# A change to a kernel

A Trainium2 kernel in Tile for eight cores. Each change is traced through the code before it is run; then its result is given, and at the end why.

## The inputs

From the reference program:

~~~python
kernel_name = 'mk_decoder_postln_d1_seqx_r8_f8d048'
~~~

The reference program's inputs, by name, type and shape, before any split over the cores:

~~~text
x: bfloat16 [32, 56, 128]
ctx_1024: bfloat16 [32, 1500, 128]
L0_attn_Wq: bfloat16 [128, 128]
L0_attn_Wk: bfloat16 [128, 128]
L0_attn_Wv: bfloat16 [128, 128]
L0_attn_Wo: bfloat16 [128, 128]
L0_attn_Ww1: bfloat16 [128, 8]
L0_attn_Ww2: bfloat16 [8, 128]
L0_attn_Wb: bfloat16 [128, 16]
L0_attn_Wf: bfloat16 [128, 16]
L0_attn_delta: bfloat16 [16]
L0_xattn_Wq: bfloat16 [128, 128]
L0_xattn_bq: bfloat16 [128]
L0_xattn_Wk: bfloat16 [128, 128]
L0_xattn_bk: bfloat16 [128]
L0_xattn_Wv: bfloat16 [128, 128]
L0_xattn_bv: bfloat16 [128]
L0_ffn_ln1_g: bfloat16 [128]
L0_ffn_ln1_b: bfloat16 [128]
L0_ffn_w_qkv: bfloat16 [128, 384]
L0_ffn_b_qkv: bfloat16 [384]
L0_ffn_w_o: bfloat16 [128, 128]
L0_ffn_b_o: bfloat16 [128]
L0_ffn_ln2_g: bfloat16 [128]
L0_ffn_ln2_b: bfloat16 [128]
L0_ffn_gate_w: bfloat16 [128, 8]
L0_ffn_gate_b: bfloat16 [8]
L0_ffn_W1: bfloat16 [8, 128, 512]
L0_ffn_b1: bfloat16 [8, 512]
L0_ffn_W2: bfloat16 [8, 512, 128]
L0_ffn_b2: bfloat16 [8, 128]
~~~

## The kernel

This version passes the check below. Parts that the changes do not touch are left out, as marked.

~~~python
import contextlib
import numpy as np
import ml_dtypes
from concourse import mybir
BF = mybir.dt.bfloat16
F32 = mybir.dt.float32
AF = mybir.ActivationFunctionType
ALU = mybir.AluOpType
AX = mybir.AxisListType
NB = 4
S = 56
D = 128
H = 16
HD = 8
NK = 1500
KC = 12
E = 8
DFF = 512
BIG = -30000.0
SCALE_HD = HD ** -0.5
EPS = 1e-5
def input_shard_spec():
    c8 = ("core_a", "core_b", "hbm")
    return {"x": (c8, None, None), "ctx_1024": (c8, None, None)}
# ... lines 25 to 37 left out
    bd = (head[:, None] == head[None, :]).astype(float)
# ... lines 39 to 59 left out
    for pp in range(2):
# ... lines 61 to 75 left out
def kernel(tc, ins, outs):
    nc = tc.nc
    out = outs[0]
    V, A, G, T = nc.vector, nc.scalar, nc.gpsimd, nc.tensor
    tabs = _consts()
    with contextlib.ExitStack() as st:
        sb = st.enter_context(tc.sbuf_pool(name="sb", bufs=1))
        ps = st.enter_context(tc.psum_pool(name="ps", bufs=7))
        pw_ = st.enter_context(tc.psum_pool(name="pw", bufs=1))
        def bank(shape, dt=F32, name="bk"):
            return ps.tile(shape, dt, name=name, tag="bank")
        def sbt(shape, dt, name):
            return sb.tile(shape, dt, name=name)
        A.preload_act_table_set("natural_log_exp_and_others")
        def load(shape, name, src, eng=nc.sync, dt=BF):
            t = sbt(shape, dt, name)
            eng.dma_start(out=t[:], in_=src)
            return t
        def row(key, n=None, lo=0):
            v = ins[key][:] if n is None else ins[key][lo:lo + n]
            return v.rearrange("(o h) -> o h", o=1)
        def col(key, lo=0, n=128):
            return ins[key][lo:lo + n].rearrange("(d o) -> d o", o=1)
# ... lines 99 to 103 left out
        Ww1 = load([128, 8], "Ww1", ins["L0_attn_Ww1"][:, :])
        Ww2 = load([8, 128], "Ww2", ins["L0_attn_Ww2"][:, :])
        Wb = load([128, 16], "Wb", ins["L0_attn_Wb"][:, :])
        Wk = load([128, 128], "Wk", ins["L0_attn_Wk"][:, :])
        Wq = load([128, 128], "Wq", ins["L0_attn_Wq"][:, :])
        Wf = load([128, 16], "Wf", ins["L0_attn_Wf"][:, :])
        dl = load([1, 16], "dl", row("L0_attn_delta"))
# ... lines 111 to 117 left out
        for pp in range(2):
# ... lines 119 to 136 left out
        def C(k):
            for i in range(2):
                if k in tabs[i][1]:
                    o, n = tabs[i][1][k]
                    return ct[i][:, o:o + n]
        ident = C("ident")
        ones = sbt([1, 128], BF, "ones")
        V.memset(ones[:], 1.0)
        onesf = sbt([1, 128], F32, "onesf")
        V.memset(onesf[:], 1.0)
# ... lines 147 to 149 left out
        V.memset(epsq[:], EPS * EPS)
        eps6 = sbt([128, 1], F32, "eps6")
        V.memset(eps6[:], 1e-6)
        with tc.manual_schedule(engines={mybir.EngineType.Pool, mybir.EngineType.DVE, mybir.EngineType.PE}):
            prall = [sbt([128, 16, 2, 8, 8], BF, "prall%d" % p) for p in range(2)]
            QS = [sbt([128, 6 * 128 + 8], BF, "QS%d" % p) for p in range(2)]
            QSv = [q[:, 0:768].rearrange("p (k b i a) -> p k b i a", k=6, b=2, i=8) for q in QS]
            Vbd = [sbt([128, 2, 8, 2, 9], BF, "Vbd%d" % p) for p in range(2)]
            P1 = [sbt([128, H, 64], BF, "P1%d" % p) for p in range(2)]
            for p in range(2):
                G.memset(prall[p][:, 9:16], 0.0)
            for p in range(2):
                V.memset(QS[p][:], 0.0)
            WbE = sbt([128, H, HD], BF, "WbE")
            G.tensor_copy(WbE[:], Wb[:].unsqueeze(2).broadcast_to([128, H, HD]))
            for p in range(2):
                G.memset(Vbd[p][:], 0.0)
                for u in range(2):
                    G.memset(Vbd[p][64 * u:64 * u + 64, :, :, u, 8:9], 1.0)
            Stf = [sbt([128, 2560], BF, "St%d" % p) for p in range(2)]
            Stv = [t[:, 0:9 * 256].rearrange("p (u s b a) -> p u s b a", u=9, s=16, b=2) for t in Stf]
            for p in range(2):
                V.tensor_copy(Stv[p][:, 0, 0:8].rearrange("p s b a -> p s (b a)"), C("vinit").unsqueeze(2).broadcast_to([128, 8, 16]))
            pxT = bank([128, 2, 128], F32, "pxT")
            xT = sbt([128, NB, 64], BF, "xT")
            for pp in range(2):
                T.matmul(pxT[:, pp, :], xn[:, pp, :], C("perm")[0:112], start=True, stop=True)
            V.tensor_copy(xT[:, 0:2].rearrange("p b c -> p (b c)"), pxT[:, 0])
            A.copy(xT[:, 2:4].rearrange("p b c -> p (b c)"), pxT[:, 1])
            pw1 = bank([8, 128], F32, "pw1")
            T.matmul(pw1[:], Ww1[:], C("ident"), start=True, stop=True)
            w1T = sbt([8, 128], BF, "w1T")
            A.copy(w1T[:], pw1[:])
            pw12 = bank([128, 128], F32, "pw12")
            T.matmul(pw12[:], w1T[:], Ww2[:], start=True, stop=True)
            W12 = sbt([128, 128], BF, "W12")
            V.tensor_copy(W12[:], pw12[:])
            lsb = sbt([128, 2, H], BF, "lsb")
            Rf = sbt([128, 2, H, 64], BF, "Rf")
            Lst = [[None, None], [None, None]]
            def logit_bank(pp, hh):
                L = bank([128, 8, 64], F32, "L")
                Lf = L[:].rearrange("p h j -> p (h j)")
                T.matmul(Lf, ident, C("causal").unsqueeze(1).broadcast_to([128, 8, 64]), start=True, stop=False, skip_group_check=True)
                T.matmul(Lf, C("onesblk"), Rf[:, pp, 8 * hh:8 * hh + 8, :].rearrange("p h j -> p (h j)"), start=False, stop=False, skip_group_check=True)
                Lst[pp][hh] = L
            def values(pp):
                pv = bank([128, 2, 128], F32, "pv")
                for e in range(2):
                    for u in range(2):
                        T.matmul(pv[64 * u:64 * u + 64, e, :], xT[:, 2 * pp + e, :], Wv[:], start=True, stop=True)
                for u in range(2):
                    A.copy(Vbd[pp][64 * u:64 * u + 64, :, :, u, 0:8],
                           pv[64 * u:64 * u + 64].rearrange("p b (k u d) -> p b k u d", u=2, d=8)[:, :, :, u, :])
            ctxT = [sbt([128, KC * 125], BF, "ctxT%d" % b) for b in range(NB)]
            Wqk = sbt([128, 128], BF, "Wqk")
            bqk = sbt([128, 1], F32, "bqk")
# ... lines 207 to 219 left out
            def ctx_unit(b, g0):
                p = bank([128, 4, 128], BF, "pc")
                for c in range(4):
                    T.transpose(p[:, c, 0:125], ctx[b][:, g0 + c, :], ident[0:125, 0:125])
                A.copy(ctxT[b][:, g0 * 125:(g0 + 4) * 125].rearrange("p (c k) -> p c k", k=125), p[:, :, 0:125])
            units = [(b, 4 * g) for b in range(NB) for g in range(3)]
            def background():
# ... lines 227 to 231 left out
                T.matmul(pWqk[:, 128:129], xWk[:], xbq[:], start=True, stop=True)
                A.copy(Wqk[:], pWqk[:, 0:128])
                A.mul(bqk[:], pWqk[:, 128:129], D ** -0.5)
                pWv = bank([128, 128], BF, "pWv")
                T.transpose(pWv[:], xWv[:], ident)
                A.copy(WvT[:], pWv[:])
                ctx_unit(*units.pop(0))
                yield
# ... lines 240 to 243 left out
                for pp in range(2):
                    ctx_unit(*units.pop(0))
                    for hh in range(2):
                        logit_bank(pp, hh)
                    yield
            def late_prep():
                with tc.issue_after(pool_mark[-1].ins):
                    G.memset(brow[:], 0.0)
                    for k in range(2):
                        G.memset(Wp[k][:], 0.0)
                        src = wqkv[:, 128 * k:128 * k + 128].rearrange("p (g i d) -> p g i d", g=4, d=8)
                        if k == 0:
                            G.tensor_scalar(out=Wp[k][:, :, :, 0:8], in0=src, scalar1=SCALE_HD, scalar2=None, op0=ALU.mult)
                        else:
                            G.tensor_copy(Wp[k][:, :, :, 0:8], src)
                    G.tensor_scalar(out=brow[:, :, :, 0:8], in0=bqkv[:].rearrange("p (g i d) -> p g i d", g=4, d=8), scalar1=SCALE_HD, scalar2=None, op0=ALU.mult)
                    for p in range(2):
                        G.memset(Vb3[p][:], 0.0)
                        for u in range(2):
                            G.memset(Vb3[p][64 * u:64 * u + 64, :, :, :, u, 8:9], 1.0)
                        G.memset(P3[p][:], 0.0)
                    G.tensor_copy(lng[:], lnp[:])
                    G.tensor_copy(identf[:], ident)
                    G.tensor_copy(gwf[:], gw[:])
                    G.tensor_copy(gbf[:], gb[:].unsqueeze(1).broadcast_to([112, 2, 8]))
                    G.tensor_copy(b1f[:], b1[:])
                yield
            def bias_prep():
                pb = bank([128, 4], F32, "pb")
                for g in range(4):
                    T.matmul(pb[:, g:g + 1], brow[:, g].rearrange("p i d -> p (i d)"), ones[:, 0:1], start=True, stop=True)
                A.copy(bq4[:], pb[:])
                pbo = bank([1, 128], F32, "pbo")
                T.matmul(pbo[:], bvc[:], w_o[:], start=True, stop=False)
                T.matmul(pbo[:], ones[:, 0:1], b_o[:], start=False, stop=True)
                A.copy(bor[:], pbo[:])
                yield
                pbb = bank([128, 128], F32, "pbb")
                T.matmul(pbb[:], onesf[:], bor[:], start=True, stop=True)
                A.copy(borb[:], pbb[:])
                yield
            warm_bank = pw_.tile([128, 512], F32, name="warm", tag="warm")
            def warm(t, reps=4):
                T.matmul(warm_bank[:, 0:128 * reps], C("bd"), t.unsqueeze(1).broadcast_to([128, reps, 128]), start=True, stop=True)
            def flip(PT, Pt, half):
                pT = bank([128, 4, 128], BF, "pT")
                for k in range(4):
                    h0 = 8 * half + 2 * k
                    T.transpose(pT[:, k, :], Pt[:, h0:h0 + 2, :].rearrange("p h j -> p (h j)"), ident)
                V.tensor_copy(PT[:, 4 * half:4 * half + 4], pT[:])
            def pv(pO, PT, Vb, half):
                for k in range(4 * half, 4 * half + 4):
                    for e in range(2):
                        T.matmul(pO[64 * e:64 * e + 64, k, :], PT[:, k, 64 * e:64 * e + 64],
                                 Vb[:, e, k].rearrange("p u d -> p (u d)"), start=True, stop=True)
            def ln_tiles(nm):
                return sbt([128, 6], F32, nm + "s"), sbt([128, 2], F32, nm + "m"), sbt([128, 2], F32, nm + "r")
            def rstd(o, mv, double=False):
                if double:
                    A.activation(o, mv[:, 1:2], AF.Ln, bias=epsq[:], scale=1.0 + EPS)
                else:
                    A.activation(o, mv[:, 1:2], AF.Ln, bias=eps5[:])
                A.activation(o, o, AF.Exp, scale=-0.5)
            def ln_apply(dst, r, m, rs, eng=None):
                (eng or V).tensor_scalar(out=dst, in0=r, scalar1=m, scalar2=rs, op0=ALU.subtract, op1=ALU.mult)
            x2 = sbt([128, 2, 128], F32, "x2")
            x3 = sbt([128, 2, 128], F32, "x3")
            xhi = sbt([128, 2, 128], BF, "xhi")
            xlo = sbt([128, 2, 128], BF, "xlo")
            h2T = sbt([128, 2, 112], BF, "h2T")
            h2Tf = sbt([128, 2, 112], F32, "h2Tf")
            last_pool, pool_mark = [None], []
            def stream(pp):
                n_ = lambda s: "%s_%d" % (s, pp)
                xTp = xT[:, 2 * pp:2 * pp + 2].rearrange("p b c -> p (b c)")
                fl = lambda t: t[:].rearrange("p b i a -> p (b i a)")
                wT = sbt([128, 2, 8, 8], BF, n_("wT"))
                bw = sbt([128, 2, 8, 8], BF, n_("bw"))
                qT = sbt([128, 2, 8, 8], BF, n_("qT"))
                sq = sbt([128, 128], BF, n_("sq"))
                zc = sbt([128, 128], F32, n_("zc"))
                ez = sbt([128, 128], F32, n_("ez"))
                li = sbt([128, 128], F32, n_("li"))
                pz = bank([128, 144], F32, "pz")
                T.matmul(pz[:, 0:128], WbE[:].rearrange("p h d -> p (h d)"), xTp, start=True, stop=True)
                pw = bank([128, 128], F32, "pw")
                T.matmul(pw[:], W12[:], xTp, start=True, stop=True)
                V.tensor_scalar(out=zc[:], in0=pz[:, 0:128], scalar1=-30.0, scalar2=None, op0=ALU.max)
                A.activation(sq[:], pw[:], AF.Square)
                V.tensor_copy(fl(wT), pw[:])
                yield
                pss = bank([128, 128], F32, "pss")
                T.matmul(pss[:], C("bd"), sq[:], start=True, stop=True)
                A.activation(ez[:], zc[:], AF.Exp, scale=-1.0)
                A.activation(ez[:], ez[:], AF.Ln, bias=1.0)
                A.activation(li[:], pss[:], AF.Ln, bias=eps6[:])
                pr = [sbt([128, 16, 2, 8], BF, n_("pr%d" % i)) for i in range(2)]
                tt = [sbt([128, 16, 2, 8], BF, n_("tt%d" % i)) for i in range(2)]
                def project(i):
                    n = 8 + i
                    wi = wT[:, :, i, :].unsqueeze(1).broadcast_to([128, n, 2, 8])
                    V.tensor_tensor(out=pr[i % 2][:, 0:n], in0=Stv[pp][:, i, 0:n], in1=wi, op=ALU.mult)
                    pd = bank([128, 16, 2, 8], F32, "pd")
                    T.matmul(pd[:, 0:n].rearrange("p s b a -> p (s b a)"), C("bd"), pr[i % 2][:, 0:n].rearrange("p s b a -> p (s b a)"), start=True, stop=True)
                    return pd
                pd = project(0)
                yield
                V.tensor_tensor(out=li[:], in0=li[:], in1=ez[:], op=ALU.add)
                A.activation(li[:], li[:], AF.Exp, scale=-1.0)
                pkq = bank([128, 2, 128], F32, "pkq")
                T.matmul(pkq[:, 0], Wk[:], xTp, start=True, stop=True)
                T.matmul(pkq[:, 1], Wq[:], xTp, start=True, stop=True)
                T.matmul(pz[:, 128:144], xTp, Wf[:], start=True, stop=False)
                T.matmul(pz[:, 128:144], ones[:], dl[:], start=False, stop=True)
                yield
                V.scalar_tensor_tensor(out=fl(bw), in0=pw[:], scalar=2.0, in1=li[:], op0=ALU.mult, op1=ALU.mult)
                A.copy(Stf[pp][:, 384:384 + 8 * 272].rearrange("p (j x) -> p j x", x=272)[:, :, 0:16].rearrange("p j (b a) -> p j b a", b=2),
                       pkq[:, 0].rearrange("p (b j a) -> p j b a", b=2, j=8))
                A.mul(fl(qT), pkq[:, 1], SCALE_HD)
                zf = pz[:, 128:144]
                az = sbt([128, 16], F32, n_("az"))
                A.activation(az[:], zf, AF.Abs)
                A.activation(az[:], az[:], AF.Exp, scale=-1.0)
                A.activation(az[:], az[:], AF.Ln, bias=1.0)
                yield
                for i in range(8):
                    n = 8 + i
                    cur, nxt = Stv[pp][:, i], Stv[pp][:, i + 1]
                    bi = bw[:, :, i, :].unsqueeze(1).broadcast_to([128, n, 2, 8])
                    qi = qT[:, :, i, :].unsqueeze(1).broadcast_to([128, n + 1, 2, 8])
                    V.tensor_tensor(out=tt[i % 2][:, 0:n], in0=pd[:, 0:n], in1=bi, op=ALU.mult)
                    yield
                    V.tensor_tensor(out=nxt[:, 0:n], in0=cur[:, 0:n], in1=tt[i % 2][:, 0:n], op=ALU.subtract)
                    yield
                    if i < 7:
                        pd = project(i + 1)
                    yield
                    if i == 0:
                        V.scalar_tensor_tensor(out=lsb[:, pp], in0=zf, scalar=0.0, in1=az[:], op0=ALU.min, op1=ALU.subtract)
                        G.tensor_tensor(out=Rf[:, pp], in0=lsb[:, pp, :].unsqueeze(2).broadcast_to([128, H, 64]),
                                        in1=C("ntri").unsqueeze(1).broadcast_to([128, H, 64]), op=ALU.mult)
                    last_pool[0] = (V if i >= 4 else G).tensor_tensor(out=prall[pp][:, 0:n + 1, :, i, :], in0=nxt[:, 0:n + 1], in1=qi, op=ALU.mult)
                    if i == 3:
                        pool_mark.append(last_pool[0])
                    if pp == 1:
                        next(bg, None)
                    yield
                fin = Stv[pp][:, 8]
                Ls = Lst[pp]
                Pe = sbt([128, 2, 8, 8], BF, n_("Pe"))
                A.copy(Pe[:], fin[:, 0:8].rearrange("p e b a -> p b a e"))
                yield
                pqt = bank([128, 2, 8, 8], F32, "pqt")
                for e in range(8):
                    T.matmul(pqt[:].rearrange("p b i a -> p (b i a)"), C("sel%d" % e), prall[pp][:, e].rearrange("p b i a -> p (b i a)"), start=(e == 0), stop=(e == 7))
                A.copy(QS[pp][:, 1:1 + 129 * 6].rearrange("p (k x) -> p k x", x=129)[:, :, 0:128].rearrange("p k (m a) -> p k m a", a=8)[:, :, :, 0],
                       pqt[:].rearrange("p b i a -> p a (b i)")[:, 1:7])
                PBD = sbt([128, 2, 5, H, 8], BF, n_("PBD"))
                for e in range(2):
                    V.tensor_tensor(out=PBD[:, e], in0=Pe[:, e, 1:6, :].unsqueeze(2).broadcast_to([128, 5, H, 8]),
                                    in1=C("bd").rearrange("p (h e) -> p h e", e=8).unsqueeze(1).broadcast_to([128, 5, H, 8]), op=ALU.mult)
                yield
                Kx = sbt([128, 2, H, 8, 6], BF, n_("Kx"))
                for e in range(2):
                    V.tensor_tensor(out=Kx[:, e], in0=fin[:, 8:16, e, 0:6].unsqueeze(1).broadcast_to([128, H, 8, 6]),
                                    in1=C("hm48").rearrange("p (h j a) -> p h j a", j=8, a=6), op=ALU.mult)
                def cross(kb):
                    for hh in range(2):
                        L4 = Ls[hh][:].rearrange("p h (j a) -> p h j a", a=8)
                        for e in range(2):
                            T.matmul(L4[64 * e:64 * e + 64, :, :, kb], QSv[pp][:, kb, e].rearrange("p i a -> p (i a)"), Kx[:, e, 8 * hh:8 * hh + 8, :, kb], start=False, stop=False, skip_group_check=True)
                def diag(a):
                    for hh in range(2):
                        L4 = Ls[hh][:].rearrange("p h (j a) -> p h j a", a=8)
                        T.matmul(L4[:, :, :, a], C("diag%d" % a), Sa[:, 8 * hh:8 * hh + 8, :], start=False, stop=False, skip_group_check=True)
                psa = bank([128, 8, H], F32, "psa")
                Sa = sbt([128, H, 8], BF, n_("Sa"))
                for kb in range(4, -1, -1):
                    na = 5 - kb
                    pR = bank([128, 2, 8, na], F32, "pR")
                    for e in range(2):
                        T.matmul(pR[:, e], PBD[:, e, kb].rearrange("p h e -> p (h e)"), QSv[pp][:, kb + 1, e, :, kb + 2:7], start=True, stop=True)
                    A.copy(QSv[pp][:, kb, :, :, kb + 2:7], pR[:])
                    if kb == 4:
                        for j in range(8):
                            T.matmul(psa[:, j, :], prall[pp][:, 8 + j].rearrange("p b i a -> p (b i a)"), C("hm"), start=True, stop=True)
                        A.copy(Sa[:], psa[:].rearrange("p j h -> p h j"))
                    elif kb == 3:
                        for a in range(3):
# ... lines 433 to 448 left out
                for hh in range(2):
                    L = Ls[hh]
# ... lines 451 to 459 left out
                PT = sbt([128, 8, 128], BF, n_("aPT"))
# ... lines 461 to 519 left out
                for c in range(3):
                    L = bank([128, 512], F32, "L2")
                    for e in range(2):
                        T.matmul(L[64 * e:64 * e + 64, 0:500], qk[:, e * 64:e * 64 + 64], ctxT[2 * pp + e][:, c * 500:c * 500 + 500], start=True, stop=True)
                    V.tensor_reduce(out=m3[:, c:c + 1], in_=L[:, 0:500], axis=AX.X, op=ALU.max, negate=False)
                    banks.append(L)
                V.tensor_reduce(out=m3[:, 3:4], in_=m3[:, 0:3], axis=AX.X, op=ALU.max, negate=True)
                yield
                PT2 = sbt([125, KC, 128], BF, n_("PT2"))
                for c in range(3):
                    if c == 1 and pp == 1:
                        yield
                    A.activation(P2[:, c * 500:c * 500 + 500], banks[c][:, 0:500], AF.Exp, bias=m3[:, 3:4], accum_out=s3[:, c:c + 1])
                    p = bank([125, 4, 128], BF, "pp2")
                    for u in range(4):
                        k = 4 * c + u
                        T.transpose(p[:, u, :], P2[:, k * 125:(k + 1) * 125], ident)
                    V.tensor_copy(PT2[:, 4 * c:4 * c + 4, :], p[:])
                rs2 = sbt([128, 1], F32, n_("rs2"))
                V.tensor_reduce(out=s3[:, 3:4], in_=s3[:, 0:3], axis=AX.X, op=ALU.add)
                V.reciprocal(rs2[:], s3[:, 3:4])
                if pp == 0:
                    yield
                pA = bank([128, 128], F32, "pA")
                for e in range(2):
                    for c in range(KC):
                        T.matmul(pA[:, 64 * e:64 * e + 64], ctx[2 * pp + e][:, c, :], PT2[:, c, 64 * e:64 * e + 64], start=(c == 0), stop=(c == KC - 1))
                AT = sbt([128, 128], BF, n_("AT"))
                V.tensor_copy(AT[:], pA[:])
                yield
                po2 = bank([128, 128], F32, "po2")
                T.matmul(po2[:], AT[:], WvT[:], start=True, stop=True)
                warm(AT[:], 2)
                r2 = sbt([128, 128], F32, n_("r2"))
                V.scalar_tensor_tensor(out=r2[:], in0=po2[:], scalar=rs2[:], in1=x1v[:], op0=ALU.mult, op1=ALU.add)
                yield
                s6, mv, rs = ln_tiles(n_("l2"))
# ... lines 557 to 575 left out
                for g in range(4):
                    T.matmul(pa[:, g, :], Wp[0][:, g].rearrange("p i d -> p (i d)"), hT[:], start=True, stop=True)
                V.tensor_tensor(out=q4[:], in0=pa[:], in1=bq4[:].unsqueeze(2).broadcast_to([128, 4, 128]), op=ALU.add)
                for g in range(4):
                    T.matmul(pc[:, g, :], Wp[1][:, g].rearrange("p i d -> p (i d)"), hT[:], start=True, stop=True)
                A.copy(k4[:], pc[:])
                ln_apply(x2[:, pp], r2[:], mv[:, 0:1], rs[:, 0:1])
                x2b = sbt([128, 128], F32, n_("x2b"))
                G.tensor_tensor(out=x2b[:], in0=x2[:, pp], in1=borb[:], op=ALU.add)
                yield
                nm3 = sbt([128, 4, 4], BF, n_("nm3"))
                P3v = P3[pp][:].rearrange("p (i g) j -> p i g j", i=4)
                Lb = [bank([128, 4, 64], F32, "L3") for i in range(4)]
                for g in range(4):
                    for i in range(4):
                        r0 = 32 * i
                        for e in range(2):
                            T.matmul(Lb[i][64 * e:64 * e + 64, g, :], q4[r0:r0 + 32, g, e * 64:e * 64 + 64], k4[r0:r0 + 32, g, e * 64:e * 64 + 64],
                                     start=(g == 0), stop=False, skip_group_check=True, tile_position=(r0, 64 * e))
                for i in range(4):
                    V.tensor_reduce(out=nm3[:, i], in_=Lb[i][:, :, 0:S], axis=AX.X, op=ALU.max, negate=True)
                    T.matmul(Lb[i][:], ident, nm3[:, i].unsqueeze(2).broadcast_to([128, 4, 64]), start=False, stop=True, skip_group_check=True)
                    A.activation(P3v[:, i, :, 0:S], Lb[i][:, :, 0:S], AF.Exp)
                    if i == 1:
                        yield
                yield
                pv3 = bank([128, 2, 128], F32, "pv")
                for e in range(2):
                    for u in range(2):
                        T.matmul(pv3[64 * u:64 * u + 64, e, :], hT[:, e * 64:e * 64 + 64], wqkv[:, 256:384], start=True, stop=True)
                for e in range(2):
                    for u in range(2):
                        A.copy(Vb3[pp][64 * u:64 * u + 64, e, :, :, u, 0:8],
                               pv3[64 * u:64 * u + 64, e].rearrange("p (k u i d) -> p u i k d", u=2, i=4, d=8)[:, u])
                PT = sbt([128, 8, 128], BF, n_("bPT"))
# ... lines 611 to 615 left out
                for half in range(2):
                    pv(pO, PT, Vb3[pp][:].rearrange("p b i k u d -> p b (i k) u d"), half)
                warm(PT[:, 7], 2)
                pO6 = pO[:].rearrange("p k (u d) -> p (k u) d", d=9)
                rc3 = sbt([128, H], F32, n_("rc3"))
# ... lines 621 to 641 left out
                rstd(rs[:, 0:1], mv)
                warm(o3T[:])
                warm(o3T[:])
                yield
                h2 = sbt([128, 128], F32, n_("h2"))
                ln_apply(h2[:], x3[:, pp], mv[:, 0:1], rs[:, 0:1])
                yield
                ptf = bank([128, 2, 64], F32, "ptf")
                T.transpose(ptf[:].rearrange("p e s -> p (e s)"), h2[:], identf[:])
                A.activation(h2T[:, pp].rearrange("p (e s) -> p e s", e=2), ptf[:, :, 0:S], AF.Identity, scale=lng[:, 2:3], bias=lng[:, 3:4])
                V.tensor_scalar(out=h2Tf[:, pp].rearrange("p (e s) -> p e s", e=2), in0=ptf[:, :, 0:S], scalar1=lng[:, 2:3], scalar2=lng[:, 3:4], op0=ALU.mult, op1=ALU.add)
                x23 = sbt([128, 128], F32, n_("x23"))
                G.tensor_tensor(out=x23[:], in0=x2[:, pp], in1=x3[:, pp], op=ALU.add)
                G.tensor_copy(xhi[:, pp], x23[:])
                G.tensor_tensor(out=xlo[:, pp], in0=x23[:], in1=xhi[:, pp], op=ALU.subtract)
                yield
            bg = background()
            live = [stream(0), stream(1)]
            def advance(rounds):
                for _ in range(rounds):
                    for s in list(live):
                        if next(s, True):
                            live.remove(s)
            advance(36)
        for _ in late_prep():
            pass
        with tc.manual_schedule(engines={mybir.EngineType.PE, mybir.EngineType.DVE, mybir.EngineType.Activation}):
            advance(8)
            bp = bias_prep()
            while live:
                advance(1)
                next(bp, None)
        h2Tv = h2T[:].rearrange("p a c -> p (a c)")
        h2Tr = h2Tf[:].rearrange("p a (c r) -> p r (a c)", r=2)
        W1v = W1[:].rearrange("p e (f c) -> p e c f", c=4)
        hids = [sbt([128, 4, 224], BF, "hid%d" % e) for e in range(E)]
        m8 = sbt([112, 2, 8], F32, "m8")
        lg = sbt([112, 2, 8], F32, "lg")
        dg = sbt([112, 2, 8], F32, "dg")
        kg = sbt([112, 2, 8], F32, "kg")
        sg = sbt([112, 2], F32, "sg")
        ew = sbt([112, 2, 8], F32, "ew")
        ewb = sbt([112, 2, 8], BF, "ewb")
        ewT = sbt([8, 2, 112], BF, "ewT")
        acc = sbt([112, 2, 128], F32, "acc")
        def first_layer(e, n_dve):
            for c2 in range(2):
                ph = bank([128, 2, 224], F32, "ph")
                for u in range(2):
                    T.matmul(ph[:, u, :], W1v[:, e, 2 * c2 + u, :], h2Tv, start=True, stop=True)
                for u in range(2):
                    c = 2 * c2 + u
                    if c < 4 - n_dve:
                        A.activation(hids[e][:, c, :], ph[:, u, :], AF.Relu, bias=b1f[:, e, c:c + 1])
                    else:
                        V.tensor_scalar(out=hids[e][:, c, :], in0=ph[:, u, :], scalar1=b1f[:, e, c:c + 1], scalar2=0.0, op0=ALU.add, op1=ALU.max)
        def second_layer(e, prev):
            po = (pw_ if e % 2 else ps).tile([112, 2, 128], F32, name="po", tag="warm" if e % 2 else "bank")
            hv = hids[e][:].rearrange("f c (p r) -> f c r p", r=2)
            for r in range(2):
                for c in range(4):
                    T.matmul(po[:, r, :], hv[:, c, r], W2[:, e, c, :], start=(c == 0), stop=(c == 3))
            for r in range(2):
                V.scalar_tensor_tensor(out=acc[:, r, :], in0=po[:, r, :], scalar=ew[:, r, e:e + 1], in1=prev[:, r, :], op0=ALU.mult, op1=ALU.add)
        with tc.manual_schedule(engines={mybir.EngineType.PE, mybir.EngineType.DVE, mybir.EngineType.Activation}):
            first_layer(0, 0)
            pg = bank([112, 2, 8], F32, "pg")
            for r in range(2):
                T.matmul(pg[:, r, :], h2Tr[:, r], gwf[:], start=True, stop=True)
            V.tensor_tensor(out=lg[:], in0=pg[:], in1=gbf[:], op=ALU.add)
            for r in range(2):
                V.max(out=m8[:, r, :], in_=lg[:, r, :])
            V.tensor_tensor(out=dg[:], in0=lg[:], in1=m8[:, :, 0:1].broadcast_to([112, 2, 8]), op=ALU.subtract)
            V.tensor_tensor(out=kg[:], in0=lg[:], in1=m8[:, :, 1:2].broadcast_to([112, 2, 8]), op=ALU.is_ge)
            A.activation(dg[:], dg[:], AF.Exp)
            first_layer(1, 2)
            V.tensor_tensor(out=dg[:], in0=dg[:], in1=kg[:], op=ALU.mult)
            V.tensor_reduce(out=sg[:], in_=dg[:], axis=AX.X, op=ALU.add)
            V.reciprocal(sg[:], sg[:])
            V.tensor_tensor(out=ew[:], in0=dg[:], in1=sg[:].unsqueeze(2).broadcast_to([112, 2, 8]), op=ALU.mult)
            V.tensor_copy(ewb[:], ew[:])
            pb2 = bank([112, 2, 128], F32, "pb2")
            for r in range(2):
                for pp in range(2):
                    for k, xx in enumerate((xhi, xlo)):
                        T.matmul(pb2[:, r, :], C("pr%d%d" % (pp, r)), xx[:, pp], start=(pp == 0 and k == 0 and r == 0), stop=False, skip_group_check=True)
            first_layer(2, 2)
            pe_ = bank([8, 2, 128], BF, "pe")
            for r in range(2):
                T.transpose(pe_[:, r, 0:112], ewb[:, r, :], ident[0:112, 0:112])
            V.tensor_copy(ewT[:], pe_[:, :, 0:112])
            first_layer(3, 1)
            for r in range(2):
                T.matmul(pb2[:, r, :], ewT[:, r], b2[:], start=False, stop=True, skip_group_check=True)
            A.copy(acc[:], pb2[:])
            second_layer(0, acc)
            for e in range(4, E):
                first_layer(e, 1 if e < 6 else 0)
                second_layer(e - 3, acc)
            for e in range(E - 3, E):
                second_layer(e, acc)
            yb = sbt([112, 2, 128], BF, "yb")
            s6 = sbt([112, 2, 6], F32, "s6")
            mv = sbt([112, 2, 2], F32, "mv")
# ... lines 746 to 748 left out
            for r in range(2):
                V.bn_aggr(out=mv[:, r], in_=s6[:, r])
            A.activation(rsf[:], mv[:, :, 1], AF.Ln, bias=eps5[0:112])
            A.activation(rsf[:], rsf[:], AF.Exp, scale=-0.5)
            for r in range(2):
                ln_apply(yb[:, r, :], acc[:, r], mv[:, r, 0:1], rsf[:, r:r + 1])
        every = sbt([112, 8, 256], BF, "every")
        with tc.collective(replica_groups=[list(range(8))], shared_outs=[every[:]], sems=1) as cc:
            (recv,) = cc.sems
            cc.remote_dma_broadcast_einops(every[:], yb[:].rearrange("p a d -> p (a d)"), remote_sem=recv, repeat="R p f -> S p R f")
# ... lines 759 to 762 left out
~~~

## The check

Each version is built for the chip and then run in the instruction-level simulator with its race detector on. The run must end, and the outputs must be finite and agree with the reference within bounds. A version can fail by a data race, a semaphore race, a deadlock, NaN or inf, wrong values, a read of memory that it has not written, or a refusal by the build. The simulator fills memory that was never written with NaN and refuses most reads of bytes that still belong to an earlier tile. Tile gives a tile its slot at its first write; tiles of one tag take their slots in the order in which the code first writes them, while other ready work may be reordered; a deadlock over slots is found when the kernel is built.

## Change 1, to the kernel above

~~~diff
--- before.py
+++ after.py
@@ -158,6 +158,7 @@
             P1 = [sbt([128, H, 64], BF, "P1%d" % p) for p in range(2)]
             for p in range(2):
                 G.memset(prall[p][:, 9:16], 0.0)
+                G.memset(prall[p][:, 0:9, :, :, 7].rearrange("p s b i -> p (s b) i"), 0.0)
             for p in range(2):
                 V.memset(QS[p][:], 0.0)
             WbE = sbt([128, H, HD], BF, "WbE")
@@ -170,20 +171,58 @@
             Stv = [t[:, 0:9 * 256].rearrange("p (u s b a) -> p u s b a", u=9, s=16, b=2) for t in Stf]
             for p in range(2):
                 V.tensor_copy(Stv[p][:, 0, 0:8].rearrange("p s b a -> p s (b a)"), C("vinit").unsqueeze(2).broadcast_to([128, 8, 16]))
+            pw1 = bank([8, 128], F32, "pw1")
+            T.matmul(pw1[:], Ww1[:], C("ident"), start=True, stop=True)
+            w1T = sbt([8, 128], BF, "w1T")
+            A.copy(w1T[:], pw1[:])
             pxT = bank([128, 2, 128], F32, "pxT")
             xT = sbt([128, NB, 64], BF, "xT")
             for pp in range(2):
                 T.matmul(pxT[:, pp, :], xn[:, pp, :], C("perm")[0:112], start=True, stop=True)
-            V.tensor_copy(xT[:, 0:2].rearrange("p b c -> p (b c)"), pxT[:, 0])
-            A.copy(xT[:, 2:4].rearrange("p b c -> p (b c)"), pxT[:, 1])
-            pw1 = bank([8, 128], F32, "pw1")
-            T.matmul(pw1[:], Ww1[:], C("ident"), start=True, stop=True)
-            w1T = sbt([8, 128], BF, "w1T")
-            A.copy(w1T[:], pw1[:])
+            V.tensor_copy(xT[:].rearrange("p b c -> p (b c)"), pxT[:].rearrange("p a c -> p (a c)"))
+            xTf = xT[:].rearrange("p b c -> p (b c)")
             pw12 = bank([128, 128], F32, "pw12")
             T.matmul(pw12[:], w1T[:], Ww2[:], start=True, stop=True)
             W12 = sbt([128, 128], BF, "W12")
-            V.tensor_copy(W12[:], pw12[:])
+            A.copy(W12[:], pw12[:])
+            pz = bank([128, 288], F32, "pz")
+            T.matmul(pz[:, 0:256], WbE[:].rearrange("p h d -> p (h d)"), xTf, start=True, stop=True)
+            pw = bank([128, 256], F32, "pw")
+            T.matmul(pw[:], W12[:], xTf, start=True, stop=True)
+            fl = lambda t: t[:].rearrange("p b i a -> p (b i a)")
+            wTa = sbt([128, NB, 8, 8], BF, "wT")
+            bwa = sbt([128, NB, 8, 8], BF, "bw")
+            qTa = sbt([128, NB, 8, 8], BF, "qT")
+            sq = sbt([128, 256], BF, "sq")
+            zc = sbt([128, 256], F32, "zc")
+            ez = sbt([128, 256], F32, "ez")
+            li = sbt([128, 256], F32, "li")
+            az = sbt([128, 32], F32, "az")
+            V.tensor_scalar(out=zc[:], in0=pz[:, 0:256], scalar1=-30.0, scalar2=None, op0=ALU.max)
+            A.activation(sq[:], pw[:], AF.Square)
+            A.activation(ez[:], zc[:], AF.Exp, scale=-1.0)
+            V.tensor_copy(fl(wTa), pw[:])
+            pss = bank([128, 256], F32, "pss")
+            T.matmul(pss[:], C("bd"), sq[:], start=True, stop=True)
+            V.tensor_scalar(out=ez[:], in0=ez[:], scalar1=1.0, scalar2=None, op0=ALU.add)
+            V.scalar_tensor_tensor(out=li[:], in0=pss[:], scalar=1e-6, in1=ez[:], op0=ALU.add, op1=ALU.mult)
+            A.activation(li[:], li[:], AF.Ln)
+            A.activation(li[:], li[:], AF.Exp, scale=-1.0)
+            pkq = bank([128, 2, 256], F32, "pkq")
+            T.matmul(pkq[:, 0], Wk[:], xTf, start=True, stop=True)
+            T.matmul(pkq[:, 1], Wq[:], xTf, start=True, stop=True)
+            for pp in range(2):
+                o = pz[:, 256 + 16 * pp:272 + 16 * pp]
+                T.matmul(o, xT[:, 2 * pp:2 * pp + 2].rearrange("p b c -> p (b c)"), Wf[:], start=True, stop=False)
+                T.matmul(o, ones[:], dl[:], start=False, stop=True)
+            for pp in range(2):
+                A.copy(Stf[pp][:, 384:384 + 8 * 272].rearrange("p (j x) -> p j x", x=272)[:, :, 0:16].rearrange("p j (b a) -> p j b a", b=2),
+                       pkq[:, 0, 128 * pp:128 * pp + 128].rearrange("p (b j a) -> p j b a", b=2, j=8))
+            A.mul(fl(qTa), pkq[:, 1], SCALE_HD)
+            zf = pz[:, 256:288]
+            A.activation(az[:], zf, AF.Abs)
+            A.activation(az[:], az[:], AF.Exp, scale=-1.0)
+            A.activation(az[:], az[:], AF.Ln, bias=1.0)
             lsb = sbt([128, 2, H], BF, "lsb")
             Rf = sbt([128, 2, H, 64], BF, "Rf")
             Lst = [[None, None], [None, None]]
@@ -247,7 +286,7 @@
                         logit_bank(pp, hh)
                     yield
             def late_prep():
-                with tc.issue_after(pool_mark[-1].ins):
+                with tc.issue_after(last_pool[0].ins):
                     G.memset(brow[:], 0.0)
                     for k in range(2):
                         G.memset(Wp[k][:], 0.0)
@@ -312,86 +351,48 @@
             xlo = sbt([128, 2, 128], BF, "xlo")
             h2T = sbt([128, 2, 112], BF, "h2T")
             h2Tf = sbt([128, 2, 112], F32, "h2Tf")
-            last_pool, pool_mark = [None], []
+            last_pool = [None]
             def stream(pp):
                 n_ = lambda s: "%s_%d" % (s, pp)
-                xTp = xT[:, 2 * pp:2 * pp + 2].rearrange("p b c -> p (b c)")
-                fl = lambda t: t[:].rearrange("p b i a -> p (b i a)")
-                wT = sbt([128, 2, 8, 8], BF, n_("wT"))
-                bw = sbt([128, 2, 8, 8], BF, n_("bw"))
-                qT = sbt([128, 2, 8, 8], BF, n_("qT"))
-                sq = sbt([128, 128], BF, n_("sq"))
-                zc = sbt([128, 128], F32, n_("zc"))
-                ez = sbt([128, 128], F32, n_("ez"))
-                li = sbt([128, 128], F32, n_("li"))
-                pz = bank([128, 144], F32, "pz")
-                T.matmul(pz[:, 0:128], WbE[:].rearrange("p h d -> p (h d)"), xTp, start=True, stop=True)
-                pw = bank([128, 128], F32, "pw")
-                T.matmul(pw[:], W12[:], xTp, start=True, stop=True)
-                V.tensor_scalar(out=zc[:], in0=pz[:, 0:128], scalar1=-30.0, scalar2=None, op0=ALU.max)
-                A.activation(sq[:], pw[:], AF.Square)
-                V.tensor_copy(fl(wT), pw[:])
-                yield
-                pss = bank([128, 128], F32, "pss")
-                T.matmul(pss[:], C("bd"), sq[:], start=True, stop=True)
-                A.activation(ez[:], zc[:], AF.Exp, scale=-1.0)
-                A.activation(ez[:], ez[:], AF.Ln, bias=1.0)
-                A.activation(li[:], pss[:], AF.Ln, bias=eps6[:])
-                pr = [sbt([128, 16, 2, 8], BF, n_("pr%d" % i)) for i in range(2)]
-                tt = [sbt([128, 16, 2, 8], BF, n_("tt%d" % i)) for i in range(2)]
+                wT, bw, qT = (t[:, 2 * pp:2 * pp + 2] for t in (wTa, bwa, qTa))
+                pr = [sbt([128, 16, 2, 7], BF, n_("pr%d" % i)) for i in range(2)]
+                tt = [sbt([128, 16, 2, 7], BF, n_("tt%d" % i)) for i in range(2)]
                 def project(i):
                     n = 8 + i
-                    wi = wT[:, :, i, :].unsqueeze(1).broadcast_to([128, n, 2, 8])
-                    V.tensor_tensor(out=pr[i % 2][:, 0:n], in0=Stv[pp][:, i, 0:n], in1=wi, op=ALU.mult)
-                    pd = bank([128, 16, 2, 8], F32, "pd")
+                    wi = wT[:, :, i, 0:7].unsqueeze(1).broadcast_to([128, n, 2, 7])
+                    V.tensor_tensor(out=pr[i % 2][:, 0:n], in0=Stv[pp][:, i, 0:n, :, 0:7], in1=wi, op=ALU.mult)
+                    pd = bank([128, 16, 2, 7], F32, "pd")
                     T.matmul(pd[:, 0:n].rearrange("p s b a -> p (s b a)"), C("bd"), pr[i % 2][:, 0:n].rearrange("p s b a -> p (s b a)"), start=True, stop=True)
                     return pd
                 pd = project(0)
-                yield
-                V.tensor_tensor(out=li[:], in0=li[:], in1=ez[:], op=ALU.add)
-                A.activation(li[:], li[:], AF.Exp, scale=-1.0)
-                pkq = bank([128, 2, 128], F32, "pkq")
-                T.matmul(pkq[:, 0], Wk[:], xTp, start=True, stop=True)
-                T.matmul(pkq[:, 1], Wq[:], xTp, start=True, stop=True)
-                T.matmul(pz[:, 128:144], xTp, Wf[:], start=True, stop=False)
-                T.matmul(pz[:, 128:144], ones[:], dl[:], start=False, stop=True)
-                yield
-                V.scalar_tensor_tensor(out=fl(bw), in0=pw[:], scalar=2.0, in1=li[:], op0=ALU.mult, op1=ALU.mult)
-                A.copy(Stf[pp][:, 384:384 + 8 * 272].rearrange("p (j x) -> p j x", x=272)[:, :, 0:16].rearrange("p j (b a) -> p j b a", b=2),
-                       pkq[:, 0].rearrange("p (b j a) -> p j b a", b=2, j=8))
-                A.mul(fl(qT), pkq[:, 1], SCALE_HD)
-                zf = pz[:, 128:144]
-                az = sbt([128, 16], F32, n_("az"))
-                A.activation(az[:], zf, AF.Abs)
-                A.activation(az[:], az[:], AF.Exp, scale=-1.0)
-                A.activation(az[:], az[:], AF.Ln, bias=1.0)
+                if pp == 1:
+                    V.scalar_tensor_tensor(out=fl(bwa), in0=pw[:], scalar=2.0, in1=li[:], op0=ALU.mult, op1=ALU.mult)
                 yield
                 for i in range(8):
                     n = 8 + i
                     cur, nxt = Stv[pp][:, i], Stv[pp][:, i + 1]
-                    bi = bw[:, :, i, :].unsqueeze(1).broadcast_to([128, n, 2, 8])
-                    qi = qT[:, :, i, :].unsqueeze(1).broadcast_to([128, n + 1, 2, 8])
+                    bi = bw[:, :, i, 0:7].unsqueeze(1).broadcast_to([128, n, 2, 7])
+                    qi = qT[:, :, i, 0:7].unsqueeze(1).broadcast_to([128, n + 1, 2, 7])
                     V.tensor_tensor(out=tt[i % 2][:, 0:n], in0=pd[:, 0:n], in1=bi, op=ALU.mult)
                     yield
-                    V.tensor_tensor(out=nxt[:, 0:n], in0=cur[:, 0:n], in1=tt[i % 2][:, 0:n], op=ALU.subtract)
+                    V.tensor_tensor(out=nxt[:, 0:n, :, 0:7], in0=cur[:, 0:n, :, 0:7], in1=tt[i % 2][:, 0:n], op=ALU.subtract)
                     yield
                     if i < 7:
                         pd = project(i + 1)
                     yield
                     if i == 0:
-                        V.scalar_tensor_tensor(out=lsb[:, pp], in0=zf, scalar=0.0, in1=az[:], op0=ALU.min, op1=ALU.subtract)
+                        if pp == 0:
+                            V.scalar_tensor_tensor(out=lsb[:].rearrange("p a h -> p (a h)"), in0=zf, scalar=0.0, in1=az[:], op0=ALU.min, op1=ALU.subtract)
                         G.tensor_tensor(out=Rf[:, pp], in0=lsb[:, pp, :].unsqueeze(2).broadcast_to([128, H, 64]),
                                         in1=C("ntri").unsqueeze(1).broadcast_to([128, H, 64]), op=ALU.mult)
-                    last_pool[0] = (V if i >= 4 else G).tensor_tensor(out=prall[pp][:, 0:n + 1, :, i, :], in0=nxt[:, 0:n + 1], in1=qi, op=ALU.mult)
-                    if i == 3:
-                        pool_mark.append(last_pool[0])
+                    (V if i >= 6 else G).tensor_tensor(out=prall[pp][:, 0:n + 1, :, i, 0:7], in0=nxt[:, 0:n + 1, :, 0:7], in1=qi, op=ALU.mult)
                     if pp == 1:
                         next(bg, None)
                     yield
                 fin = Stv[pp][:, 8]
                 Ls = Lst[pp]
-                Pe = sbt([128, 2, 8, 8], BF, n_("Pe"))
-                A.copy(Pe[:], fin[:, 0:8].rearrange("p e b a -> p b a e"))
+                Pe = sbt([128, 2, 5, 8], BF, n_("Pe"))
+                A.copy(Pe[:], fin[:, 0:8, :, 1:6].rearrange("p e b a -> p b a e"))
                 yield
                 pqt = bank([128, 2, 8, 8], F32, "pqt")
                 for e in range(8):
@@ -400,12 +401,12 @@
                        pqt[:].rearrange("p b i a -> p a (b i)")[:, 1:7])
                 PBD = sbt([128, 2, 5, H, 8], BF, n_("PBD"))
                 for e in range(2):
-                    V.tensor_tensor(out=PBD[:, e], in0=Pe[:, e, 1:6, :].unsqueeze(2).broadcast_to([128, 5, H, 8]),
+                    (G if e * pp else V).tensor_tensor(out=PBD[:, e], in0=Pe[:, e].unsqueeze(2).broadcast_to([128, 5, H, 8]),
                                     in1=C("bd").rearrange("p (h e) -> p h e", e=8).unsqueeze(1).broadcast_to([128, 5, H, 8]), op=ALU.mult)
                 yield
                 Kx = sbt([128, 2, H, 8, 6], BF, n_("Kx"))
                 for e in range(2):
-                    V.tensor_tensor(out=Kx[:, e], in0=fin[:, 8:16, e, 0:6].unsqueeze(1).broadcast_to([128, H, 8, 6]),
+                    last_pool[0] = (G if e * pp else V).tensor_tensor(out=Kx[:, e], in0=fin[:, 8:16, e, 0:6].unsqueeze(1).broadcast_to([128, H, 8, 6]),
                                     in1=C("hm48").rearrange("p (h j a) -> p h j a", j=8, a=6), op=ALU.mult)
                 def cross(kb):
                     for hh in range(2):
@@ -538,8 +539,7 @@
                 rs2 = sbt([128, 1], F32, n_("rs2"))
                 V.tensor_reduce(out=s3[:, 3:4], in_=s3[:, 0:3], axis=AX.X, op=ALU.add)
                 V.reciprocal(rs2[:], s3[:, 3:4])
-                if pp == 0:
-                    yield
+                yield
                 pA = bank([128, 128], F32, "pA")
                 for e in range(2):
                     for c in range(KC):
@@ -596,8 +596,6 @@
                     V.tensor_reduce(out=nm3[:, i], in_=Lb[i][:, :, 0:S], axis=AX.X, op=ALU.max, negate=True)
                     T.matmul(Lb[i][:], ident, nm3[:, i].unsqueeze(2).broadcast_to([128, 4, 64]), start=False, stop=True, skip_group_check=True)
                     A.activation(P3v[:, i, :, 0:S], Lb[i][:, :, 0:S], AF.Exp)
-                    if i == 1:
-                        yield
                 yield
                 pv3 = bank([128, 2, 128], F32, "pv")
                 for e in range(2):
@@ -662,11 +660,12 @@
                     for s in list(live):
                         if next(s, True):
                             live.remove(s)
-            advance(36)
-        for _ in late_prep():
-            pass
+            advance(33)
         with tc.manual_schedule(engines={mybir.EngineType.PE, mybir.EngineType.DVE, mybir.EngineType.Activation}):
-            advance(8)
+            advance(3)
+            for _ in late_prep():
+                pass
+            advance(13)
             bp = bias_prep()
             while live:
                 advance(1)
@@ -681,7 +680,6 @@
         kg = sbt([112, 2, 8], F32, "kg")
         sg = sbt([112, 2], F32, "sg")
         ew = sbt([112, 2, 8], F32, "ew")
-        ewb = sbt([112, 2, 8], BF, "ewb")
         ewT = sbt([8, 2, 112], BF, "ewT")
         acc = sbt([112, 2, 128], F32, "acc")
         def first_layer(e, n_dve):
@@ -719,24 +717,23 @@
             V.tensor_reduce(out=sg[:], in_=dg[:], axis=AX.X, op=ALU.add)
             V.reciprocal(sg[:], sg[:])
             V.tensor_tensor(out=ew[:], in0=dg[:], in1=sg[:].unsqueeze(2).broadcast_to([112, 2, 8]), op=ALU.mult)
-            V.tensor_copy(ewb[:], ew[:])
             pb2 = bank([112, 2, 128], F32, "pb2")
             for r in range(2):
                 for pp in range(2):
                     for k, xx in enumerate((xhi, xlo)):
                         T.matmul(pb2[:, r, :], C("pr%d%d" % (pp, r)), xx[:, pp], start=(pp == 0 and k == 0 and r == 0), stop=False, skip_group_check=True)
             first_layer(2, 2)
-            pe_ = bank([8, 2, 128], BF, "pe")
-            for r in range(2):
-                T.transpose(pe_[:, r, 0:112], ewb[:, r, :], ident[0:112, 0:112])
-            V.tensor_copy(ewT[:], pe_[:, :, 0:112])
-            first_layer(3, 1)
+            first_layer(3, 2)
+            pe_ = pw_.tile([8, 2, 112], F32, name="pe", tag="warm")
+            for r in range(2):
+                T.transpose(pe_[:, r, :], ew[:, r, :], identf[0:112, 0:112])
+            V.tensor_copy(ewT[:], pe_[:])
             for r in range(2):
                 T.matmul(pb2[:, r, :], ewT[:, r], b2[:], start=False, stop=True, skip_group_check=True)
             A.copy(acc[:], pb2[:])
             second_layer(0, acc)
             for e in range(4, E):
-                first_layer(e, 1 if e < 6 else 0)
+                first_layer(e, 1 if e < 5 else 0)
                 second_layer(e - 3, acc)
             for e in range(E - 3, E):
                 second_layer(e, acc)
~~~

### Trace

1. Hunks in order.
   - `prall` gains a Pool memset of column a=7, rows 0:9.
   - The preamble takes over the work both streams did. New tiles are `pz` [128,288], `pw`, `pss`, `pkq` [128,2,256] on tag "bank", and SBUF tiles `wT`, `bw`, `qT`, `sq`, `zc`, `ez`, `li`, `az`.
   - `late_prep` hangs on `last_pool[0].ins`.
   - `stream` works on a in 0:7 and loses three yields. `bw` is written by pp=1, and `lsb` by pp=0.
   - The prall product goes to V from i=6. `Pe` shrinks to 5 columns, and one `PBD` and one `Kx` half go to Pool.
   - The yield before `pA` becomes unconditional, and the one inside the L3 loop goes.
   - Rounds become 33, 3, `late_prep`, 13.
   - The router transpose becomes F32 in the "warm" bank, and the `first_layer` splits change.

2. Memset. `prall[p][:, 0:9, :, :, 7]` has strides 128, 64, 8. Merging s and b gives 18 steps of 64, then 8 of 8, which is a legal SBUF operand on Pool. With `prall[p][:, 9:16]`, all a=7 entries are defined. Rows 0:9 for a 0..6 get a write at every i, since n+1 ≥ 9.

3. Preamble banks. F32 `pkq` is 2·256·4 = 2048 bytes, exactly one bank; `pz` is 1152. The tiles in order are pw1, pxT, pw12, pz, pw, pss, pkq: seven for seven slots. The eighth, stream 0's `pd`, needs one released. pw1 is done after `A.copy(w1T[:], pw1[:])` and pxT after the xT copy, and neither waits on `pd`. `pw` lives until `bw`, `pz` until `lsb`. This closes.

4. Accumulation in `pz`. The Wf group for pp=0 starts with start=True at columns 256:272, which clears the written bits of the whole bank. The Trainium skill's PSUM page says `first_mm` clears bits and not data, so columns 0:256 keep their sums. The `dl` matmul then adds on 256:272, and only afterwards does pp=1 start at 272:288. No group is open when another starts.

5. Engine order in the preamble. DVE runs xT, zc, wT, ez+1, li. PE runs pw1, pxT, pw12, pz, pw, pss, pkq, Wf. pss waits on `sq` (ScalarE, from pw), and li waits on pss and ez. Every wait points to earlier-traced work, so no cycle appears.
   - `li` takes one PSUM input (`pss`) and one SBUF input (`ez`), and `bw` takes `pw` and `li`. The PSUM limit of one tensor input holds.

6. Arithmetic. Before: exp(-(ln(1+ez)+ln(pss+1e-6))). Now: exp(-ln((pss+1e-6)(1+ez))). These are the same. ez is at most e^30 because `zc` is clamped at -30, so the product stays finite; the argument is at least about 1e-6.

7. Is `bw` read before it is written? Round 1 runs stream 0 up to its yield, then stream 1, which writes the whole `bwa`. Stream 0 first reads `bw` at i=0 in round 2. `lsb` for both pairs is written by stream 0 at i=0 in the same round, before stream 1's `Rf`. Columns 256+16·pp map to `lsb[:, pp]`. Both orders hold.

8. Is a=7 really spare? The old code reads `pqt` only for a 1:7, `Kx` for 0:6, and `QSv` up to 7 exclusive in the `pR` matmuls; `cross` takes `QSv` whole, where a=7 is still zero from its memset. Eight steps i times seven blocks a make S=56. `pr`, `tt`, `pd` are all 7 wide and agree.
   - State, i=0: n=8, `cur` is vinit; `nxt` gets rows 0:8, row 8 comes from the K copy at 384 = u 1, s 8.
   - i=4: n=12, rows 0:11 come from the update and row 11 from j=3.
   - i=7: n=15; `nxt` row 15 at u=8 is j=7.
   - Columns a=7 of updated rows stay unwritten, so each reader matters. `cur`, the project step and the prall product take 0:7, `Pe` takes 1:6, `Kx` 0:6. No printed reader takes a=7. `prall` a=7 is zero and feeds `pqt` and `psa` with finite data; those are padding rows.

9. Shapes. `pd[:, 0:n]` is at most 15·14=210 columns, contiguous. `Pe[:, e]` [128,5,8] replaces the slice 1:6. The tensor_tensor operands keep at most three free dims, as `wi` already had.

10. Pool operands. `PBD` and `Kx` with pp=1, e=1 read `Pe`, `fin`, and constants loaded into `ct`, all SBUF, so the rule that Pool has no PSUM access is kept. Cross-engine order against PE readers is generated from tile access.

11. `issue_after`. One yield plus 32 loop yields make 33 rounds. Round 34 is Pe, 35 PBD, 36 Kx. Stream 1 runs last and its e=1 step puts a Pool instruction into `last_pool[0]`. So `.ins` exists and is on Pool, and the late memsets come after it.

12. `late_prep` three rounds later: does round 36 read `Wp`, `Vb3`, `P3`, `identf`? That segment covers Kx and the start of the kb loop, and the printed readers are in the third attention and after it. This closes on printed lines.

13. `bias_prep` now starts after round 49. `bq4` is traced after round 50 and `borb` after round 51, so q4 and x2b must fall at round 52 or later. Previously the bound was old round 47, or 44 in new numbers for pp=0. Between Kx and q4 the printed yields for pp=0 are four. The rest lie in lines 433 to 448, 451 to 459, 461 to 519 and 557 to 575, left out. Fifteen to sixteen segments covering five kb trips, softmax, projection, norm, cross attention and norm is a plausible count, but it cannot be formed here.

14. Slots, with pp=1 one round behind in the third attention. Cross attention: 3+3 L2 banks and one `pp2` make 7; stream 0's exps release its three before stream 1 asks for another. Third attention: four `Lb` are now finished in one segment, so fewer overlap than with the old mid-loop yield. Nothing printed exceeds seven.

15. Router. `ew` F32 is transposed with `identf` F32 into F32 `pe_`, as `h2` already is: 896 bytes in the single "warm" slot. `warm_bank` had its last write in the streams, and `pe_` is read by the `ewT` copy before `second_layer(1)` writes its "warm" tile. PE order is warm, pe, po, with no circular wait. `ewb` has no printed reader left. `first_layer` splits only move work between engines.

16. Weighing. No certain fault was found. The riskiest access is the read of `bq4` and `borb` against the later `bias_prep`, whose round count is partly left out. The riskiest new printed access is the unwritten a=7 state, closed by `fin[:, 0:8, :, 1:6]` and the 0:7 slices. The forecast is that the version passes; if not, the first failure would most likely be an unwritten read.

Verdict before the run: it passes the check (chance of passing: 80 in 100).

### Result

The version passed the check.

## Why change 1 passed

A near version read memory that it had not written, or went out of bounds:

~~~text
concourse.bass_interp.WorkerFailure: Worker process crashed during simulation: 1 (exit code 1), 2 (exit code 1), 3 (exit code 1), 4 (exit code 1), 5 (exit code 1), 6 (exit code 1), 7 (exit code 1), 8 (exit code 1)
Worker 1 raised RuntimeError: Attempt to read data for sbuf tensor St0_203 (id: 51) accessed memory that's partially uninitialized
(The other workers' errors are in this exception's `raised`, and on stderr.)
~~~

From that version to this one:

~~~diff
--- before.py
+++ after.py
@@ -392,6 +392,6 @@
                 fin = Stv[pp][:, 8]
                 Ls = Lst[pp]
-                Pe = sbt([128, 2, 8, 8], BF, n_("Pe"))
-                A.copy(Pe[:], fin[:, 0:8].rearrange("p e b a -> p b a e"))
+                Pe = sbt([128, 2, 5, 8], BF, n_("Pe"))
+                A.copy(Pe[:], fin[:, 0:8, :, 1:6].rearrange("p e b a -> p b a e"))
                 yield
                 pqt = bank([128, 2, 8, 8], F32, "pqt")
@@ -402,5 +402,5 @@
                 PBD = sbt([128, 2, 5, H, 8], BF, n_("PBD"))
                 for e in range(2):
-                    (G if e * pp else V).tensor_tensor(out=PBD[:, e], in0=Pe[:, e, 1:6, :].unsqueeze(2).broadcast_to([128, 5, H, 8]),
+                    (G if e * pp else V).tensor_tensor(out=PBD[:, e], in0=Pe[:, e].unsqueeze(2).broadcast_to([128, 5, H, 8]),
                                     in1=C("bd").rearrange("p (h e) -> p h e", e=8).unsqueeze(1).broadcast_to([128, 5, H, 8]), op=ALU.mult)
                 yield
~~~

The easiest place to break is the state tile. The update now writes `nxt[:, 0:n, :, 0:7]`, so in `Stv[pp][:, 8]` rows 0 to 7 have seven of eight `a` columns written. Nothing else writes their `a=7`: the vinit copy fills only `u=0`, and the K copy fills only row `8+j` at `u=1+j`.

Every printed reader must therefore stay off that column. The product, update and `prall` lines take `0:7`, `Kx` takes `0:6`, and `A.copy(Pe[:], fin[:, 0:8, :, 1:6]...)` takes only the five columns that `PBD` uses.

The near version copied `fin[:, 0:8]` with all eight columns into an 8-wide `Pe`, although `PBD` then used only `Pe[:, e, 1:6, :]`. Its message, "sbuf tensor St0_203 ... partially uninitialized", names the state tile of pair 0. The message does not name the reading line, but the two versions differ only in `Pe` with this copy and in the slice that `PBD` takes; of these lines only the copy reads the state tile, so the copy is the refused read.

The rule comes from the message and the stated check: a copy's read is refused over unwritten bytes even if the result is later dropped. Before the change the update wrote all eight columns, so the wide copy was safe. `prall`, still read full width, has its `a=7` filled by the new Pool memset in rows 0 to 8 and by the older one in rows 9 to 15.

On a chip. No chip run of this version is shown, and a pass in the simulator leaves that open.

The trace in hindsight. The forecast was right. Step 8 decided it: it stated that "Columns a=7 of updated rows stay unwritten" and checked each reader, `Pe` at `1:6` among them, which is exactly what separates this version from the near one. Step 2 covers the matching bytes of `prall`.

In step 7, "in the same round" holds for `lsb` only as the round of stream 1's `Rf`, which is round 5 (three yields of the i=0 trip come first), not round 2.

Step 13 rested on left-out yields: "a plausible count, but it cannot be formed here". Its bounds recount correctly (33+3+13 = 49, `bq4` after 50, `borb` after 51). Steps 12 and 14 also leaned on unprinted stream lines. The pass settles these doubts: in the simulator, no unwritten read of `bq4`, `borb` or the `late_prep` tiles, and at the build, no deadlock over slots.

To carry over. When a change narrows the columns that a loop writes in a tile, check every later reader's slice against the written columns, including copies whose extra columns are never used downstream. A column that is copied and then discarded still fails the check if it was never written.
